# A change to a kernel

A Trainium2 kernel in raw Bass. Each change is traced through the code before it is run; then its result is given, and at the end why.

## The inputs

The reference program's inputs, by name, type and shape:

~~~text
x: float32 [64, 128, 128]
adj: float32 [64, 128, 128]
L0_gnn_W: float32 [128, 128]
L0_gnn_b: float32 [128]
L1_gnn_W1: float32 [128, 64]
L1_gnn_b1: float32 [128]
L1_gnn_W2: float32 [128, 128]
L1_gnn_b2: float32 [128]
L1_gnn_Wa: float32 [128, 128]
L1_gnn_Wd1: float32 [128, 128]
L1_gnn_bd1: float32 [128]
L1_gnn_Wd2: float32 [128, 128]
L1_gnn_bd2: float32 [128]
L2_gnn_W1: float32 [128, 128]
L2_gnn_b1: float32 [128]
L2_gnn_W2: float32 [128, 128]
L2_gnn_b2: float32 [128]
L2_gnn_W_ih: float32 [384, 128]
L2_gnn_W_hh: float32 [384, 128]
L2_gnn_b_ih: float32 [384]
L2_gnn_b_hh: float32 [384]
L3_gnn_W: float32 [256, 128]
L3_gnn_b: float32 [128]
~~~

## The kernel

This version passes the check below. Parts that the changes do not touch are left out, as marked.

~~~python
from contextlib import ExitStack
import numpy as np
import concourse.bass as bass
from concourse import mybir
F32 = mybir.dt.float32
BF16 = mybir.dt.bfloat16
I32 = mybir.dt.int32
ALU = mybir.AluOpType
ACT = mybir.ActivationFunctionType
AX = mybir.AxisListType
B, N, D = 64, 128, 128
NG = 64
# ... lines 13 to 21 stand in the diff
STEPS = G * UNROLL
NO_SLOT = 200.0
CUTOFF = 5.0
WIDTH = np.float32(CUTOFF) / np.float32(NG - 1)
COEFF = float(np.float32(-0.5) / (WIDTH * WIDTH))
LN2 = float(np.log(2.0))
SOFT_MAX = 20.0
EXP_MAX = float(np.exp(SOFT_MAX))
LN_EPS = 1e-5
# ... lines 31 to 36 stand in the diff
def active(h, n):
    return not isinstance(h, int) or 0 <= h < n
def group_steps(eng, body, depth, head=6):
# ... lines 40 to 46 left out
def chunk_steps(eng, step, depth):
    for k in range(UNROLL):
        step(0, k, k)
    with eng.Fori(1, G) as m:
        for k in range(UNROLL):
            step(m, k, m * UNROLL + k)
    for k in range(depth):
        step(G, k, STEPS + k)
def graph_steps(eng, body, depth):
    for t in range(4):
        body(t, t % 2)
    with eng.Fori(0, (B - 4) // 2) as i:
        for u in range(2):
# ... lines 60 to 65 stand in the diff
def carries():
    side = [None] * UNROLL
    for k in reversed(range(UNROLL)):
# ... lines 69 to 75 stand in the diff
    ctx = ExitStack()
    with ctx:
        def sb(name, shape, dt=F32):
            return ctx.enter_context(nc.sbuf_tensor(name, shape, dt))
        def sem(name):
            return ctx.enter_context(nc.semaphore(name))
        X = sb("X", [128, B * D])
        AT = sb("AT", [128, B * N])
        YR = sb("YR", [128, 2, B * N])
        Y, R = YR[:, 0, :], YR[:, 1, :]
        RANK = sb("RANK", [128, B * N], BF16)
        IOTA = sb("IOTA", [128, (NS + 4) * N], BF16)
        WT = sb("WT", [128, NW, 128])
        W0 = sb("W0", [128, 128])
        W3 = sb("W3", [128, 2, 128])
        ident = sb("ident", [128, 128])
# ... lines 92 to 97 stand in the diff
        STATB = sb("STATB", [128, 2, GB * 8 + 16])
# ... lines 99 to 105 stand in the diff
        b1c, b2c, bd1c, m1c = (COLB[:, k:k + 1] for k in range(4))
        brz = COLB[:, 4:6]
        bin_, bhn = COLB[:, 6:7], COLB[:, 9:10]
        offc = COLB[:, 10:11]
        bih, bhh = COLB[:, 4:7], COLB[:, 7:10]
        DEG, LNS, LNB = STAT[:, 0, :], STAT[:, 1, :], STAT[:, 2, :]
        def bank(k, n=1):
            return PS[:, k * 512:(k + n) * 512]
        class Carve:
            def __init__(self):
                self.at = 0
# ... lines 117 to 123 stand in the diff
        def by4(ap):
            return ap.rearrange("p (b n) -> p b n", b=GB)
# ... lines 126 to 130 left out
        s_gp = sem("gpsimd_constants")
# ... lines 132 to 140 left out
        s_rank = sem("rank_counted")
        s_rks = sem("rank_stored")
# ... lines 143 to 171 left out
        s_io = sem("iota_moved")
# ... lines 173 to 176 left out
        s_l3 = {n: sem(f"l3_{n}") for n in ("ac0", "ac1", "act", "ac", "oh", "c1", "r1", "c2", "c3",
                                            "z", "acc", "fold", "x")}
        s_l3r = sem("l3_relu")
        s_l3p = sem("l3_remainders")
        s_gl = {n: sem(f"l3g_{n}") for n in ("ac", "act", "acs", "sh", "oh", "c1", "r1", "c2", "c3", "z",
# ... lines 182 to 187 stand in the diff
            eng.sem_inc(s_passed, 1)
        c = Carve()
# ... lines 190 to 193 left out
        ADJ = [c(GC), c(GC)]
        MASK = [c(GC // 2, BF16), c(GC // 2, BF16)]
# ... lines 196 to 198 left out
        HB = [c(GC), c(GC)]
        TB = [c(GC), c(GC)]
        XB = [c(GC), c(GC)]
        UB = [c(GC), c(GC)]
        VB = [c(GC), c(GC)]
        RZ = [c(2 * GC), c(2 * GC)]
# ... lines 205 to 212 left out
        GS = [c(CC), c(CC)]
        HS = c(10 * N).rearrange("p (s i) -> p s i", i=N)
# ... lines 215 to 240 stand in the diff
                    one_round(r)
                    if last_dma:
# ... lines 243 to 248 stand in the diff
            def load_adj(t, u):
                if not active(t, G):
# ... lines 251 to 262 left out
            def save_ac(base):
                def step(m, k, t):
                    h = t - 1
                    if not active(h, STEPS):
                        return
                    sp.wait_ge(s_zc, due(h + 1, base))
                    sp.dma_start(acD[bass.ds(h + base, 1)].rearrange("c h w -> (c h) w"),
                                 ZC[0:NG + 1:NG, :]).then_inc(s_acd, 16)
                return step
            chunk_steps(sp, save_ac(0), 1)
# ... lines 273 to 279 stand in the diff
            sp.wait_ge(s_phase, 30)
            sp.drain().then_inc(s_phase, 1)
# ... lines 282 to 307 left out
        def _(pool):
            nc.gpsimd.memset(ident[:, :], 0.0).then_inc(s_gp, 1)
            nc.gpsimd.memset(identb[:, :], 0.0).then_inc(s_gp, 1)
            nc.gpsimd.memset(upto[:, :], 0.0).then_inc(s_gp, 1)
            nc.gpsimd.memset(ones[:, :], 1.0).then_inc(s_gp, 1)
            nc.gpsimd.memset(MLN2[:, :], -LN2).then_inc(s_gp, 1)
            nc.gpsimd.memset(PINF[:, :], -0.5).then_inc(s_gp, 1)
# ... lines 315 to 321 stand in the diff
                                    base=0, pattern=[[-1, 128]], channel_multiplier=1).then_inc(s_gp, 1)
            nc.gpsimd.affine_select(out=upto[:, :], in_=upto[:, :], compare_op=ALU.is_gt, fill=1.0,
                                    base=0, pattern=[[1, 128]], channel_multiplier=-1).then_inc(s_gp, 1)
            for at, n in ((0, NS), (NS, 4)):
# ... lines 326 to 336 stand in the diff
            pool.wait_ge(s_phase, 5)
            def ln_root(layer, add_bias=None):
# ... lines 339 to 359 left out
            def weigh(base, rbase):
                def step(m, k, t):
                    if not active(t, STEPS):
                        return
                    u = k % 2
                    b, slot, split = place(m, k)
                    if slot == 0 or split:
                        b2, q = (b + 1, 2 * k // BPG + 1) if split else (b, 2 * k // BPG)
                        pool.wait_ge(s_gp2, due((b2 - 1) * BPG, base * 2))
                        pool.sem_inc(s_passed, 1)
                        nc.gpsimd.tensor_copy(RF[q % 2], R[:, gsl(b2, 128)]).then_inc(s_rf, 1)
                    pool.wait_ge(s_oh, due(t + 1, base))
                    pool.wait_ge(s_z, due(t - 1, base))
                    pool.sem_inc(s_passed, 1)
                    nc.gpsimd.tensor_tensor(slots_of(PA[u], split), slots_of(OH[u], split),
                                            spread(AT, b, split), ALU.mult).then_inc(s_pa, 1)
                    pool.wait_ge(s_pa, due(t + 1, base))
                    pool.wait_ge(s_gp2, due(2 * (t - 1), base * 2))
                    nc.gpsimd.tensor_tensor(PA2[u], PA[u], PA[u], ALU.mult).then_inc(s_pa2, 1)
                return step
# ... lines 380 to 386 stand in the diff
                if active(t, G):
                    pool.wait_ge(s_p5[6], due(t - 1))
                    nc.gpsimd.tensor_tensor(by4(XB[u]), by4(X[:, gsl(t)]),
                                            ROWB[:, 1:2, :].to_broadcast([128, GB, 128]), ALU.add)\
# ... lines 391 to 397 left out
            def blend(t, u):
                h = t - 1
                if active(h, G):
# ... lines 401 to 406 left out
                    nc.gpsimd.tensor_tensor(UB[v], UB[v], RZ[v][:, GC:2 * GC], ALU.mult).then_inc(s_p8[7], 1)
                    pool.wait_ge(s_p8[7], due(h + 1))
                    nc.gpsimd.tensor_tensor(UB[v], UB[v], NB_[v], ALU.add).then_inc(s_p8[8], 1)
# ... lines 410 to 415 stand in the diff
            many = pool.value_load(FLAG[0:1, 0:1], min_val=0, max_val=1)
            with pool.If(many > 0):
                pool.nop()
            with pool.Else():
                def remainders(t, u):
                    if active(t, B):
# ... lines 422 to 427 left out
                        nc.gpsimd.tensor_tensor(PARTS[u][:, 2], REM[u], PARTS[u][:, 1], ALU.subtract)\
                          .then_inc(s_l3["c3"], 1)
                graph_steps(pool, remainders, 0)
            pool.drain().then_inc(s_phase, 1)
# ... lines 432 to 438 stand in the diff
                    nc.vector.reduce_sum(DEG[:, bass.ds(t * GB, GB)], by4(ADJ[u]), AX.X).then_inc(s_deg, 1)
                    dve.wait_ge(s_at, due(t + 1))
                    dve.wait_ge(s_rank, due(t - 1))
                    nc.vector.tensor_scalar(MASK[u], AT[:, gsl(t)], 0.0, None, ALU.not_equal).then_inc(s_mask, 1)
# ... lines 443 to 445 left out
                if active(h, G):
                    dve.wait_ge(s_rank, due(h + 1))
                    dve.wait_ge(s_mask, due(h * 2 + 2))
                    nc.vector.tensor_tensor(RANK[:, gsl(h)], RANK[:, gsl(h)], bank(2 + (1 - u)), ALU.add)\
# ... lines 450 to 455 stand in the diff
            nc.vector.tensor_tensor(COLB[:, 4:6], COLB[:, 4:6], COLB[:, 7:9], ALU.add).then_inc(s_prep, 1)
            nc.vector.reduce_sum(SUMW2, NATW[:, W2, :], AX.X).then_inc(s_prep, 1)
            nc.vector.tensor_tensor(W3[:, 0, :], W3N[:, 0, :], W3N[:, 1, :], ALU.subtract).then_inc(s_prep, 1)
            nc.vector.tensor_copy(W3[:, 1, :], W3N[:, 1, :]).then_inc(s_prep, 1)
            dve.wait_ge(s_prep, 5)
# ... lines 461 to 470 stand in the diff
            def ln_stats(layer, t, u):
# ... lines 472 to 522 left out
            def edges1(base, rbase, general):
                def step(m, k, t):
# ... lines 525 to 561 left out
                    if active(h, STEPS):
                        pre = bank(2 if u == 0 else 6, 2)
# ... lines 564 to 572 left out
            many = dve.value_load(FLAG[0:1, 0:1], min_val=0, max_val=1)
            with dve.If(many > 0):
                with dve.Fori(1, NR) as r:
                    nc.vector.tensor_scalar(IOTA[:, :], IOTA[:, :], float(NS), None, ALU.add).then_inc(s_io, 1)
# ... lines 577 to 582 stand in the diff
                if active(t, G):
                    dve.wait_ge(s_p5[0], due(t + 1))
                    dve.wait_ge(s_p5[5], due(t - 1))
                    nc.vector.tensor_scalar(TB[u], bank(u), bd1c, SOFT_MAX, ALU.add, ALU.min).then_inc(s_p5[1], 1)
# ... lines 587 to 646 left out
            with dve.If(many > 0):
# ... lines 648 to 652 left out
                with dve.Fori(0, B) as b:
# ... lines 654 to 667 left out
                    with dve.Fori(0, NR) as r:
# ... lines 669 to 673 left out
                        nc.vector.tensor_scalar(SHR[:, :], RANK[:, gsl(b, N)], SHV[:, 0:1], None, ALU.add)\
                          .then_inc(s_gl["sh"], 1)
# ... lines 676 to 682 stand in the diff
                        dve.wait_ge(s_gl["acc"], due(n * BPG + 1))
                        nc.vector.tensor_scalar(AC[0], bank(6)[:, 0:NS], 0.0, None, ALU.max)\
# ... lines 685 to 687 left out
                        for kb in range(BPG):
                            dve.wait_ge(s_gl["z"], due(n * BPG + kb + 2))
                            dve.wait_ge(s_gl["acc"], due(n * BPG + kb + 1))
                            for q in range(4):
                                s = kb * 4 + q
                                last = nc.vector.scalar_tensor_tensor(
# ... lines 694 to 703 left out
                    nc.vector.tensor_tensor(X[:, gsl(b, D)], X[:, gsl(b, D)], ACC[0][:, 0, :], ALU.add)\
                      .then_inc(s_gl["x"], 1)
# ... lines 706 to 738 stand in the diff
                        nc.vector.tensor_tensor(a[:, 0, :], a[:, 0, :], a[:, 1, :], ALU.max)\
                          .then_inc(s_l3["fold"], 1)
                        dve.wait_ge(s_l3["fold"], due(h * 2 + 2))
                        nc.vector.tensor_tensor(X[:, gsl(h, D)], X[:, gsl(h, D)], a[:, 0, :], ALU.add)\
# ... lines 743 to 747 left out
        def _(act):
# ... lines 749 to 820 left out
            def edges1(base):
                def step(m, k, t):
                    h = t - 1
                    if active(h, STEPS):
                        u = (k - 1) % 2
                        act.wait_ge(s_z, due(h + 1, base))
                        act.wait_ge(s_acd, due(h * 16, base * 16))
                        nc.scalar.copy(ZC, bank(0)).then_inc(s_zc, 1)
                        act.wait_ge(s_pre, due(h - 1, base))
                        nc.scalar.activation(GA[u], bank(0), ACT.Square, bias=offc).then_inc(s_sq, 1)
                        act.wait_ge(s_sq, due(h + 1, base))
                        nc.scalar.activation(GA[u], GA[u], ACT.Exp, scale=COEFF).then_inc(s_g, 1)
                    e = t - 2
                    if active(e, STEPS):
                        v = k % 2
                        act.wait_ge(s_hm, due(e - 1, base))
                        act.wait_ge(s_gp2, due(2 * e + 1, base * 2))
                        nc.scalar.copy(GS[v][:, 0:HC], bank(1)).then_inc(s_gc, 1)
                        act.wait_ge(s_pre, due(e + 1, base))
                        act.wait_ge(s_wf, due(e - 1, base))
                        nc.scalar.activation(SP[v], bank(2 if v == 0 else 6, 2), ACT.Exp, bias=b1c).then_inc(s_ex, 1)
                        act.wait_ge(s_min, due(e + 1, base))
                        nc.scalar.activation(SP[v], SP[v], ACT.Ln, bias=1.0).then_inc(s_ln, 1)
                        act.wait_ge(s_gp2, due(2 * e + 2, base * 2))
                        nc.scalar.copy(GS[v][:, HC:CC], bank(1)).then_inc(s_gc, 1)
                return step
# ... lines 847 to 853 stand in the diff
                if active(t, G):
                    act.wait_ge(s_p5[1], due(t + 1))
                    nc.scalar.activation(TB[u], TB[u], ACT.Exp).then_inc(s_p5[2], 1)
# ... lines 857 to 910 left out
            many = act.value_load(FLAG[0:1, 0:1], min_val=0, max_val=1)
            with act.If(many > 0):
                act.nop()
# ... lines 914 to 932 stand in the diff
                            nc.scalar.copy(PARTS[u][:, 1], REM[u]).then_inc(s_l3["c2"], 1)
                graph_steps(act, edges3, 1)
            act.drain().then_inc(s_phase, 1)
            act.wait_ge(s_phase, 50)
# ... lines 937 to 943 stand in the diff
                    pe.wait_ge(s_at, due(t - 1))
                    for q in range(GB):
                        last = nc.tensor.transpose(bank(u)[:, q * N:(q + 1) * N], ADJ[u][:, q * N:(q + 1) * N],
                                                   ident[:, :])
                    last.then_inc(s_tp, 1)
                h = t - 1
# ... lines 950 to 958 stand in the diff
                    last = nc.tensor.transpose(bank(4 + k // GB)[:, (q - k) * 128:(q - k + 1) * 128],
                                               NATW[:, q, :], ident[:, :])
                last.then_inc(s_wt, 1)
# ... lines 962 to 969 left out
            def layer0(t, u):
                h = t - 2
                if active(h, G):
                    pe.wait_ge(s_h, due(h + 1))
                    pe.wait_ge(s_p2[1], due(h - 1))
                    for q in range(GB):
                        last = mm(bank(u)[:, q * N:(q + 1) * N], HB[u][:, q * D:(q + 1) * D],
# ... lines 977 to 1012 left out
            def edges1(base, rbase):
                def step(m, k, t):
# ... lines 1015 to 1022 left out
                    if active(e, STEPS):
# ... lines 1024 to 1038 left out
                        for q in range(2):
                            last = mm(bank((2 if v == 0 else 6) + q), WT[q * NG:(q + 1) * NG, W1, :],
# ... lines 1041 to 1052 left out
                    if active(f, STEPS):
                        filters(1).then_inc(s_wf, 1)
                return step
# ... lines 1056 to 1062 stand in the diff
                if active(t, G):
                    pe.wait_ge(s_p5[4], due(t - 1))
                    mm(bank(u), WT[:, WD1, :], Y[:, gsl(t)], start=True, stop=True).then_inc(s_p5[0], 1)
                h = t - 2
                if active(h, G):
                    pe.wait_ge(s_p5[4], due(h + 1))
                    pe.wait_ge(s_p5[6], due(h - 1))
                    for q in range(GB):
                        last = mm(bank(2 + u)[:, q * D:(q + 1) * D], TB[u][:, q * N:(q + 1) * N], WT[:, WD2, :],
# ... lines 1072 to 1174 left out
            with pe.Else():
                def edges3(t, u):
                    if active(t, B):
# ... lines 1178 to 1180 left out
                        nc.tensor.transpose(bank(6 + u)[:, 0:NS], ACT_[u][0:NS, :], ident[0:NS, 0:NS])\
                            .then_inc(s_l3["act"], 1)
                    h = t - 1
                    if active(h, B):
# ... lines 1185 to 1195 stand in the diff
            pe.wait_ge(s_phase, 50)
_INS = ['x', 'adj', 'L0_gnn_W', 'L0_gnn_b', 'L1_gnn_W1', 'L1_gnn_b1', 'L1_gnn_W2', 'L1_gnn_b2', 'L1_gnn_Wa',
        'L1_gnn_Wd1', 'L1_gnn_bd1', 'L1_gnn_Wd2', 'L1_gnn_bd2', 'L2_gnn_W1', 'L2_gnn_b1', 'L2_gnn_W2',
        'L2_gnn_b2', 'L2_gnn_W_ih', 'L2_gnn_W_hh', 'L2_gnn_b_ih', 'L2_gnn_b_hh', 'L3_gnn_W', 'L3_gnn_b']
def kernel(**inputs):
# ... lines 1201 to 1203 left out
    arrays, io = {}, {}
    for name in _INS:
        a = np.ascontiguousarray(inputs[name])
        arrays[name + "_dram"] = a
        io[name] = nc.dram_tensor(name + "_dram", a.shape, mybir.dt.from_np(a.dtype), kind="ExternalInput").ap()
    io["out"] = nc.dram_tensor("out_dram", (B, N, D), F32, kind="ExternalOutput").ap()
# ... lines 1210 to 1212 left out
~~~

## The check

Each version is built for the chip and then run in the instruction-level simulator with its race detector on. The run must end, and the outputs must be finite and agree with the reference within bounds. A version can fail by a data race, a semaphore race, a deadlock, NaN or inf, wrong values, a read of memory that it has not written, or a refusal by the build. The simulator fills memory that was never written with NaN and refuses most reads of bytes that still belong to an earlier tile.

## Change 1, to the kernel above

~~~diff
--- before.py
+++ after.py
@@ -13,9 +13,12 @@
 GB = 4
 G = B // GB
 GC = GB * D
-NS = 16
+NS = 12
+NS3 = 20
+LATE = NS3 - NS
 NR = -(-N // NS)
 BPG = NS // 4
+BPG3 = NS3 // 4
 CC = 2 * GC
 HC = GC
 UNROLL = GB * BPG // 2
@@ -31,6 +34,7 @@
 DEG_EPS = 1e-8
 WA, W1, W2, WD1, WD2, M1, M2, IH, HH = 0, 1, 2, 3, 4, 5, 6, 7, 10
 NW = 13
+WORK_SIZE = 12900
 LOADS = 26
 def due(value, base=0):
     return 0 if isinstance(value, int) and value <= 0 else value + base
@@ -60,6 +64,14 @@
             body(i * 2 + (4 + u), u)
     for t in range(B, B + depth):
         body(t, t % 2)
+def late_steps(eng, body):
+    for t in range(8):
+        body(t, t % 2, t % 4)
+    with eng.Fori(0, (G - 8) // 4) as i:
+        for k in range(4):
+            body(i * 4 + (8 + k), k % 2, k)
+    for t in range(G, G + 6):
+        body(t, t % 2, t % 4)
 def place(m, k):
     j = 2 * k
     return m * GB + j // BPG, 4 * (j % BPG), j % BPG == BPG - 1
@@ -69,7 +81,8 @@
         _, slot, split = place(0, k)
         if slot or split:
             after_ = side[k + 1] if k + 1 < UNROLL else None
-            side[k] = 0 if split else 9 if after_ == 0 else 0
+            after_split = k > 0 and place(0, k - 1)[2]
+            side[k] = 0 if split else 9 if after_ == 0 or after_split else 0
     return side
 CARRY = carries()
 def build(nc, io):
@@ -92,6 +105,16 @@
         identb = sb("identb", [128, 128], BF16)
         upto = sb("upto", [128, 128], BF16)
         ones = sb("ones", [128, NG])
+        onesb = sb("onesb", [128, 128], BF16)
+        OV = sb("OV", [128, B])
+        OVB = sb("OVB", [128, B], BF16)
+        OFFE = sb("OFFE", [128, B])
+        OFFI = sb("OFFI", [128, B])
+        ACL = sb("ACL", [128, B * LATE])
+        IOTAC = sb("IOTAC", [128, N])
+        NEGC = sb("NEGC", [1, GC], BF16)
+        CS = sb("CS", [128, LATE])
+        B2R = sb("B2R", [128, N])
         ROWB = sb("ROWB", [128, 4, 128])
         COLB = sb("COLB", [128, 16])
         STAT = sb("STAT", [128, 3, B])
@@ -99,7 +122,7 @@
         ONE = sb("ONE", [1, 128])
         MX = sb("MX", [128, 24])
         FLAG = sb("FLAG", [1, 8], I32)
-        WORK = sb("WORK", [128, 14000])
+        WORK = sb("WORK", [128, WORK_SIZE])
         PS = ctx.enter_context(nc.psum_tensor("PS", [128, 8 * 512], F32))
         acD = nc.dram_tensor("ac_slots", (NR * STEPS, 2, HC), F32, kind="Internal").ap()
         ac_rows = acD.rearrange("c h w -> (c h w)").rearrange("(g s i) -> g s i", s=NS, i=N)
@@ -117,7 +140,7 @@
             def __call__(self, words, dt=F32):
                 a = WORK[:, self.at:self.at + words]
                 self.at += words
-                assert self.at <= 14000, self.at
+                assert self.at <= WORK_SIZE, self.at
                 return a if dt == F32 else a.bitcast(dt)
         def gsl(t, k=GC):
             return bass.ds(t * k, k)
@@ -182,6 +205,11 @@
                                              "acc", "fold", "x")}
         s_out = sem("out_stored")
         s_flag = sem("flag_made")
+        s_off = sem("late_offsets")
+        s_ladj = [sem("late_adj0"), sem("late_adj1")]
+        s_late = {n: sem(f"late_{n}") for n in (
+            "edge", "ri", "rib", "ofb", "ag", "ags", "ma", "rk", "pa", "pa2", "z", "sm", "sq", "g", "rit", "ritc",
+            "d1", "d", "pre", "gath", "acv", "acl", "ex", "mn", "ln", "sp", "wf", "m1", "m2", "y", "ya", "b2")}
         def leave_round(eng, r):
             eng.drain().then_inc(s_gen, 1)
             eng.wait_ge(s_gen, due(r * 5))
@@ -215,26 +243,43 @@
         YT = c(N)
         RF = [c(128), c(128)]
         c = Carve()
-        OH3 = [c(NS * N // 2, BF16).rearrange("p (s i) -> p s i", i=N) for _ in range(2)]
+        LADJ = [c(GC), c(GC)]
+        RI = [c(GC) for _ in range(4)]
+        RIT = [c(GC) for _ in range(4)]
+        UPTO = c(GC)
+        OFB = [c(GC // 2, BF16) for _ in range(2)]
+        RIB = [c(GC // 2, BF16) for _ in range(2)]
+        AGS = [c(GC), c(GC)]
+        MA = [c(GC // 2, BF16) for _ in range(2)]
+        LPA = [c(GC), c(GC)]
+        LPA2 = [c(GC), c(GC)]
+        LGA = c(GC)
+        LSP = [c(GC), c(GC)]
+        LM = c(GC)
+        LD1 = c(GB * LATE)
+        LD = [c(GB * LATE), c(GB * LATE)]
+        c = Carve()
+        OH3 = [c(NS3 * N // 2, BF16).rearrange("p (s i) -> p s i", i=N) for _ in range(2)]
         PARTS = [c(3 * D, BF16).rearrange("p (k w n) -> p k w n", k=3, w=2) for _ in range(2)]
         REM = [c(2 * D).rearrange("p (w n) -> p w n", w=2) for _ in range(2)]
         ACT_ = [c(N), c(N)]
         AC = [c(NS), c(NS)]
         ACC = [c(GC).rearrange("p (s o) -> p s o", o=D) for _ in range(2)]
-        MSG = [[c(GC).rearrange("p (s o) -> p s o", o=D) for _ in range(BPG - 1)] for _ in range(2)]
+        MSG = [[c(GC).rearrange("p (s o) -> p s o", o=D) for _ in range(BPG3 - 1)] for _ in range(2)]
         SHR = c(N // 2, BF16)
         SHV = c(1)
+        IOTA3 = c(NS3 * N // 2, BF16).rearrange("p (s i) -> p s i", i=N)
         def spread(ap, b, split):
             if split:
                 return ap[:, bass.ds(b * N, 2 * N)].rearrange("p (g a i) -> p g a i", g=2, a=1)\
                     .to_broadcast([128, 2, 4, N])
             return ap[:, gsl(b, N)].rearrange("p (a i) -> p a i", a=1).to_broadcast([128, 8, N])
         def spread_rank(b):
-            return RANK[:, gsl(b, N)].rearrange("p (a i) -> p a i", a=1).to_broadcast([128, NS, N])
+            return RANK[:, gsl(b, N)].rearrange("p (a i) -> p a i", a=1).to_broadcast([128, NS3, N])
         def slots_of(ap, split):
             return ap.rearrange("p (g s i) -> p g s i", g=2, i=N) if split else \
                 ap.rearrange("p (s i) -> p s i", i=N)
-        def general_rounds(eng, one_round, last_dma=False):
+        def general_rounds(eng, one_round, late, last_dma=False):
             many = eng.value_load(FLAG[0:1, 0:1], min_val=0, max_val=1)
             with eng.If(many > 0):
                 with eng.Fori(1, NR) as r:
@@ -243,6 +288,12 @@
                         eng.wait_ge(s_acd, due((r + 1) * (16 * STEPS)))
                         eng.sem_inc(s_passed, 1)
                     leave_round(eng, r)
+            with eng.Else():
+                late_steps(eng, late)
+        def slot_adj(v, b, s):
+            return AC[v][:, s:s + 1] if s < NS else ACL[:, bass.ds(b * LATE + (s - NS), 1)]
+        def g4(ap, q):
+            return ap[:, q * N:(q + 1) * N]
         block = ctx.enter_context(nc.Block())
         @block.sync
         def _(sp):
@@ -273,7 +324,12 @@
             sp.wait_ge(s_acd, 16 * STEPS)
             sp.drain().then_inc(s_phase, 1)
             sp.wait_ge(s_phase, 20)
-            general_rounds(sp, lambda r: chunk_steps(sp, save_ac(r * STEPS), 1), last_dma=True)
+            def late(t, u, r4):
+                if active(t, G):
+                    sp.wait_ge(s_late["ag"], due(t - 1))
+                    sp.dma_start(by4(LADJ[u]), io["adj"][bass.ds(t * GB, GB), :, :]
+                                 .rearrange("b i j -> i b j")).then_inc(s_ladj[u], 16)
+            general_rounds(sp, lambda r: chunk_steps(sp, save_ac(r * STEPS), 1), late, last_dma=True)
             sp.drain().then_inc(s_phase, 1)
             sp.wait_ge(s_phase, 25)
             sp.drain().then_inc(s_phase, 1)
@@ -315,7 +371,8 @@
             nc.gpsimd.memset(MX[:, :], 0.0).then_inc(s_gp, 1)
             nc.gpsimd.memset(COLB[:, 11:16], -0.5).then_inc(s_gp, 1)
             nc.gpsimd.memset(ONE[:, :], 1.0).then_inc(s_gp, 1)
-            pool.wait_ge(s_gp, 9)
+            nc.gpsimd.memset(onesb[:, :], 1.0).then_inc(s_gp, 1)
+            pool.wait_ge(s_gp, 10)
             nc.gpsimd.affine_select(out=ident[:, :], in_=ident[:, :], compare_op=ALU.not_equal, fill=1.0,
                                     base=0, pattern=[[-1, 128]], channel_multiplier=1).then_inc(s_gp, 1)
             nc.gpsimd.affine_select(out=identb[:, :], in_=identb[:, :], compare_op=ALU.not_equal, fill=1.0,
@@ -326,11 +383,18 @@
                 nc.gpsimd.iota(IOTA[:, at * N:(at + n) * N].rearrange("p (s i) -> p s i", i=N),
                                pattern=[[1, n], [0, N]], base=1, channel_multiplier=0,
                                allow_small_or_imprecise_dtypes=True).then_inc(s_gp, 1)
+            nc.gpsimd.iota(IOTAC[:, :], pattern=[[1, N]], base=1, channel_multiplier=0,
+                           allow_small_or_imprecise_dtypes=True).then_inc(s_gp, 1)
+            nc.gpsimd.iota(NEGC[0:1, :].rearrange("p (g c) -> p g c", g=GB), pattern=[[0, GB], [-1, N]],
+                           base=-(NS + 1), channel_multiplier=0, allow_small_or_imprecise_dtypes=True)\
+              .then_inc(s_gp, 1)
+            nc.gpsimd.iota(CS[:, :], pattern=[[-1, LATE]], base=0, channel_multiplier=1,
+                           allow_small_or_imprecise_dtypes=True).then_inc(s_gp, 1)
             for h in range(2):
-                pool.wait_ge(s_gp, 14 + h)
+                pool.wait_ge(s_gp, 18 + h)
                 nc.gpsimd.iota(offc[h * NG:(h + 1) * NG, :], pattern=[[0, 1]], base=0, channel_multiplier=1,
                                allow_small_or_imprecise_dtypes=True).then_inc(s_gp, 1)
-            pool.wait_ge(s_gp, 16)
+            pool.wait_ge(s_gp, 20)
             pool.wait_ge(s_d0, 1)
             nc.gpsimd.tensor_tensor(DEG, DEG, PINF, ALU.pow).then_inc(s_d0, 1)
             pool.drain().then_inc(s_phase, 1)
@@ -380,7 +444,17 @@
             chunk_steps(pool, weigh(0, 0), 0)
             pool.drain().then_inc(s_phase, 1)
             pool.wait_ge(s_phase, 20)
-            general_rounds(pool, lambda r: chunk_steps(pool, weigh(r * STEPS, r * B), 0))
+            def late(t, u, r4):
+                h = t - 3
+                if active(h, G):
+                    v = 1 - u
+                    pool.wait_ge(s_late["pa"], due(h + 1))
+                    pool.wait_ge(s_late["gath"], due(h - 1))
+                    nc.gpsimd.tensor_tensor(LPA2[v], LPA[v], LPA[v], ALU.mult).then_inc(s_late["pa2"], 1)
+                if active(t, G):
+                    pool.wait_ge(s_late["edge"], due(2 * (t + 1)))
+                    nc.gpsimd.tensor_tensor(RI[r4], RI[r4], UPTO, ALU.mult).then_inc(s_late["ri"], 1)
+            general_rounds(pool, lambda r: chunk_steps(pool, weigh(r * STEPS, r * B), 0), late)
             pool.drain().then_inc(s_phase, 1)
             pool.wait_ge(s_phase, 25)
             def xb1(t, u):
@@ -410,6 +484,9 @@
             group_steps(pool, blend, 1)
             pool.drain().then_inc(s_phase, 1)
             pool.wait_ge(s_phase, 40)
+            for at in range(0, NS3, 4):
+                nc.gpsimd.iota(IOTA3[:, at:at + 4, :], pattern=[[1, 4], [0, N]], base=at + 1,
+                               channel_multiplier=0, allow_small_or_imprecise_dtypes=True).then_inc(s_io, 1)
             group_steps(pool, ln_root(3), 0)
             pool.drain().then_inc(s_phase, 1)
             pool.wait_ge(s_phase, 45)
@@ -432,7 +509,7 @@
             pool.wait_ge(s_phase, 50)
         @block.vector
         def _(dve):
-            dve.wait_ge(s_gp, 16)
+            dve.wait_ge(s_gp, 20)
             def ranks(t, u):
                 if active(t, G):
                     dve.wait_ge(s_adj[u], (t - u) * 8 + 16)
@@ -450,6 +527,8 @@
                       .then_inc(s_rks, 1)
                     nc.vector.reduce_max(MX[0:1, bass.ds(h, 1)], PS[0:1, (3 - u) * 512:(4 - u) * 512], AX.X)\
                       .then_inc(s_rks, 1)
+                    nc.vector.tensor_scalar(OV[:, bass.ds(h * GB, GB)], bank(4 + (1 - u))[:, 0:GB], -float(NS), 0.0,
+                                            ALU.add, ALU.max).then_inc(s_rks, 1)
             group_steps(dve, ranks, 1)
             nc.vector.tensor_scalar(offc, offc, -float(WIDTH), None, ALU.mult).then_inc(s_prep, 1)
             dve.wait_ge(s_w, 16 * LOADS)
@@ -461,10 +540,20 @@
             nc.vector.scalar_tensor_tensor(b2c, SUMW2, -LN2, b2c, ALU.mult, ALU.add).then_inc(s_prep, 1)
             dve.wait_ge(s_deg, G)
             nc.vector.tensor_scalar(DEG, DEG, DEG_EPS, None, ALU.add).then_inc(s_d0, 1)
-            dve.wait_ge(s_rks, 2 * G)
-            nc.vector.reduce_max(MX[0:1, G:G + 1], MX[0:1, 0:G], AX.X).then_inc(s_flag, 1)
+            dve.wait_ge(s_rks, 3 * G)
+            nc.vector.tensor_copy(OVB[:, :], OV[:, :]).then_inc(s_off, 1)
+            dve.wait_ge(s_off, 2)
+            nc.vector.tensor_copy(OFFI[:, :], bank(7)[:, 0:B]).then_inc(s_off, 1)
+            nc.vector.tensor_tensor(OFFE[:, :], bank(7)[:, 0:B], OV[:, :], ALU.subtract).then_inc(s_off, 1)
+            dve.wait_ge(s_off, 4)
+            nc.vector.reduce_max(MX[0:1, G + 1:G + 2], OFFI[0:1, :], AX.X).then_inc(s_flag, 1)
             dve.wait_ge(s_flag, 1)
-            nc.vector.tensor_scalar(FLAG[0:1, 0:1], MX[0:1, G:G + 1], float(NS) + 0.5, None, ALU.is_gt)\
+            nc.vector.tensor_scalar(MX[0:1, G:G + 1], MX[0:1, G + 1:G + 2], float(NS3 - N), None, ALU.add)\
+              .then_inc(s_flag, 1)
+            dve.wait_ge(s_flag, 2)
+            nc.vector.reduce_max(MX[0:1, G + 2:G + 3], MX[0:1, 0:G + 1], AX.X).then_inc(s_flag, 1)
+            dve.wait_ge(s_flag, 3)
+            nc.vector.tensor_scalar(FLAG[0:1, 0:1], MX[0:1, G + 2:G + 3], float(NS3) + 0.5, None, ALU.is_gt)\
               .then_inc(s_flag, 1)
             dve.drain().then_inc(s_phase, 1)
             dve.wait_ge(s_phase, 5)
@@ -577,6 +666,70 @@
                     dve.wait_ge(s_io, r)
                     chunk_steps(dve, edges1(r * STEPS, (r * 2) * G, True), 4)
                     leave_round(dve, r)
+            with dve.Else():
+                nc.vector.tensor_scalar(LM[:, 0:N], ident[:, :], b2c, None, ALU.mult).then_inc(s_late["b2"], 1)
+                def late(t, u, r4):
+                    v = 1 - u
+                    h = t - 6
+                    if active(h, G):
+                        dve.wait_ge(s_late["y"], due(h + 1))
+                        nc.vector.tensor_tensor(Y[:, gsl(h)], Y[:, gsl(h)], bank(1), ALU.add)\
+                          .then_inc(s_late["ya"], 1)
+                    h = t - 5
+                    if active(h, G):
+                        dve.wait_ge(s_late["wf"], due(h + 1))
+                        dve.wait_ge(s_late["b2"], 3)
+                        dve.wait_ge(s_late["y"], due(h))
+                        nc.vector.tensor_tensor(by4(LM), by4(bank(7)), B2R[:, :].rearrange("p (a n) -> p a n", a=1)
+                                                .to_broadcast([128, GB, N]), ALU.add).then_inc(s_late["m1"], 1)
+                        dve.wait_ge(s_late["m1"], due(h + 1))
+                        dve.wait_ge(s_late["gath"], due(h + 1))
+                        nc.vector.tensor_tensor(LM, LM, bank(6), ALU.mult).then_inc(s_late["m2"], 1)
+                    h = t - 4
+                    if active(h, G):
+                        dve.wait_ge(s_late["ex"], due(h + 1))
+                        nc.vector.tensor_scalar(LSP[u], LSP[u], EXP_MAX, None, ALU.min).then_inc(s_late["mn"], 1)
+                    h = t - 2
+                    if active(h, G):
+                        dve.wait_ge(s_late["rk"], due(h + 1))
+                        dve.wait_ge(s_late["ags"], due(h + 1))
+                        dve.wait_ge(s_late["z"], due(h - 1))
+                        dve.wait_ge(s_late["sm"], due(h - 1))
+                        dve.wait_ge(s_late["pa2"], due(h - 1))
+                        nc.vector.scalar_tensor_tensor(LPA[u], bank(2), 0.0, AGS[u], ALU.is_equal, ALU.mult)\
+                          .then_inc(s_late["pa"], 1)
+                    h = t - 3
+                    if active(h, G):
+                        offs, adj_c = (bank(5)[:, k:k + GB].rearrange("p (g a) -> p g a", a=1)
+                                       .to_broadcast([128, GB, LATE]) for k in (GB, 0))
+                        d1, d = (a.rearrange("p (g s) -> p g s", g=GB) for a in (LD1, LD[v]))
+                        dve.wait_ge(s_late["sm"], due(h + 1))
+                        dve.wait_ge(s_late["d"], due(h))
+                        nc.vector.tensor_tensor(d1, CS[:, :].rearrange("p (a s) -> p a s", a=1)
+                                                .to_broadcast([128, GB, LATE]), offs, ALU.is_equal)\
+                          .then_inc(s_late["d1"], 1)
+                        dve.wait_ge(s_late["d1"], due(h + 1))
+                        dve.wait_ge(s_late["acv"], due(h - 1))
+                        nc.vector.tensor_tensor(d, d1, adj_c, ALU.mult).then_inc(s_late["d"], 1)
+                    h = t - 1
+                    if active(h, G):
+                        dve.wait_ge(s_late["ags"], due(h + 1))
+                        dve.wait_ge(s_late["rk"], due(h - 1))
+                        nc.vector.tensor_scalar(MA[v], AGS[v], 0.0, None, ALU.not_equal).then_inc(s_late["ma"], 1)
+                    h = t - 4
+                    if active(h, G):
+                        dve.wait_ge(s_late["ln"], due(h + 1))
+                        nc.vector.scalar_tensor_tensor(LSP[u], bank(4), b1c, LSP[u], ALU.add, ALU.max)\
+                          .then_inc(s_late["sp"], 1)
+                    if active(t, G):
+                        c_ = IOTAC[:, :].rearrange("p (a n) -> p a n", a=1).to_broadcast([128, GB, N])
+                        lo, hi = (o[:, bass.ds(t * GB, GB)].rearrange("p (g a) -> p g a", a=1)
+                                  .to_broadcast([128, GB, N]) for o in (OFFE, OFFI))
+                        dve.wait_ge(s_late["rit"], due(t - 3))
+                        nc.vector.tensor_tensor(by4(RI[r4]), c_, lo, ALU.is_gt).then_inc(s_late["edge"], 1)
+                        dve.wait_ge(s_late["ri"], due(t))
+                        nc.vector.tensor_tensor(by4(UPTO), c_, hi, ALU.is_le).then_inc(s_late["edge"], 1)
+                late_steps(dve, late)
             dve.drain().then_inc(s_phase, 1)
             dve.wait_ge(s_phase, 25)
             def nodes1(t, u):
@@ -676,7 +829,7 @@
                         dve.wait_ge(s_gl["sh"], due(b * (2 * NR + 1) + r * 2 + 5))
                         dve.wait_ge(s_gl["z"], due(n * BPG + 1))
                         nc.vector.tensor_tensor(
-                            OH3[0], SHR[:, :].rearrange("p (a i) -> p a i", a=1).to_broadcast([128, NS, N]),
+                            OH3[0][:, 0:NS, :], SHR[:, :].rearrange("p (a i) -> p a i", a=1).to_broadcast([128, NS, N]),
                             IOTA[:, 0:NS * N].rearrange("p (s i) -> p s i", i=N), ALU.is_equal)\
                           .then_inc(s_gl["oh"], 1)
                         dve.wait_ge(s_gl["act"], due(n + 2))
@@ -706,33 +859,32 @@
             with dve.Else():
                 def edges3(t, u):
                     if active(t, B):
-                        dve.wait_ge(s_l3["z"], due((t - 1) * BPG))
-                        nc.vector.tensor_tensor(OH3[u], spread_rank(t), IOTA[:, 0:NS * N]
-                                                .rearrange("p (s i) -> p s i", i=N), ALU.is_equal)\
+                        dve.wait_ge(s_l3["z"], due((t - 1) * BPG3))
+                        nc.vector.tensor_tensor(OH3[u], spread_rank(t), IOTA3, ALU.is_equal)\
                           .then_inc(s_l3["oh"], 1)
                         dve.wait_ge(s_l3["act"], due(t + 1))
-                        dve.wait_ge(s_l3r, due((t - 1) * (BPG - 1)))
+                        dve.wait_ge(s_l3r, due((t - 1) * (BPG3 - 1)))
                         nc.vector.tensor_scalar(AC[u], bank(6 + u)[:, 0:NS], 0.0, None, ALU.max)\
                           .then_inc(s_l3["ac"], 1)
                     h = t - 1
                     if active(h, B):
                         v = 1 - u
                         a, msg = ACC[v], MSG[v]
-                        for kb in range(1, BPG - 1):
-                            dve.wait_ge(s_l3r, due(h * (BPG - 1) + kb + 1))
+                        for kb in range(1, BPG3 - 1):
+                            dve.wait_ge(s_l3r, due(h * (BPG3 - 1) + kb + 1))
                             if kb > 1:
-                                dve.wait_ge(s_l3["acc"], due(h * (BPG - 1) + kb - 1))
+                                dve.wait_ge(s_l3["acc"], due(h * (BPG3 - 1) + kb - 1))
                             nc.vector.tensor_tensor(a, msg[0] if kb == 1 else a, msg[kb], ALU.max)\
                               .then_inc(s_l3["acc"], 1)
-                        dve.wait_ge(s_l3["z"], due(h * BPG + BPG))
-                        dve.wait_ge(s_l3["acc"], due(h * (BPG - 1) + BPG - 2))
+                        dve.wait_ge(s_l3["z"], due(h * BPG3 + BPG3))
+                        dve.wait_ge(s_l3["acc"], due(h * (BPG3 - 1) + BPG3 - 2))
                         for q in range(4):
-                            s = (BPG - 1) * 4 + q
+                            s = (BPG3 - 1) * 4 + q
                             last = nc.vector.scalar_tensor_tensor(
-                                a[:, q, :], bank(BPG - 1)[:, q * D:(q + 1) * D], AC[v][:, s:s + 1], a[:, q, :],
+                                a[:, q, :], bank(BPG3 - 1)[:, q * D:(q + 1) * D], slot_adj(v, h, s), a[:, q, :],
                                 ALU.mult, ALU.max)
                         last.then_inc(s_l3["acc"], 1)
-                        dve.wait_ge(s_l3["acc"], due((h + 1) * (BPG - 1)))
+                        dve.wait_ge(s_l3["acc"], due((h + 1) * (BPG3 - 1)))
                         nc.vector.tensor_tensor(a[:, 0:2, :], a[:, 0:2, :], a[:, 2:4, :], ALU.max)\
                           .then_inc(s_l3["fold"], 1)
                         dve.wait_ge(s_l3["fold"], due(h * 2 + 1))
@@ -847,7 +999,49 @@
             chunk_steps(act, edges1(0), 3)
             act.drain().then_inc(s_phase, 1)
             act.wait_ge(s_phase, 20)
-            general_rounds(act, lambda r: chunk_steps(act, edges1(r * STEPS), 3))
+            def late(t, u, r4):
+                v = 1 - u
+                if isinstance(t, int) and t == 0:
+                    act.wait_ge(s_late["b2"], 2)
+                    nc.scalar.copy(B2R[:, :], bank(7)[:, 0:N]).then_inc(s_late["b2"], 1)
+                h = t - 4
+                if active(h, G):
+                    act.wait_ge(s_late["pre"], due(h + 1))
+                    act.wait_ge(s_late["wf"], due(h - 1))
+                    nc.scalar.activation(LSP[u], bank(4), ACT.Exp, bias=b1c).then_inc(s_late["ex"], 1)
+                h = t - 1
+                if active(h, G):
+                    act.wait_ge(s_late["ag"], due(h + 1))
+                    act.wait_ge(s_late["pa"], due(h - 1))
+                    nc.scalar.copy(AGS[v], bank(0)).then_inc(s_late["ags"], 1)
+                h = t - 4
+                if active(h, G):
+                    act.wait_ge(s_late["mn"], due(h + 1))
+                    nc.scalar.activation(LSP[u], LSP[u], ACT.Ln, bias=1.0).then_inc(s_late["ln"], 1)
+                h = t - 3
+                if active(h, G):
+                    act.wait_ge(s_late["z"], due(h + 1))
+                    act.wait_ge(s_late["pre"], due(h))
+                    nc.scalar.activation(LGA[0:NG, :], bank(3)[0:NG, :], ACT.Square, bias=offc[0:NG, :])\
+                      .then_inc(s_late["sq"], 1)
+                    act.wait_ge(s_late["sq"], due(h + 1))
+                    nc.scalar.activation(LGA[0:NG, :], LGA[0:NG, :], ACT.Exp, scale=COEFF)\
+                      .then_inc(s_late["g"], 1)
+                    act.wait_ge(s_late["rit"], due(h + 1))
+                    act.wait_ge(s_late["y"], due(h - 3))
+                    nc.scalar.copy(RIT[(r4 - 3) % 4], bank(1)).then_inc(s_late["ritc"], 1)
+                if active(t, G):
+                    act.wait_ge(s_late["rk"], due(t - 1))
+                    nc.scalar.copy(by4(OFB[u]), OFFE[:, bass.ds(t * GB, GB)].rearrange("p (g a) -> p g a", a=1)
+                                   .to_broadcast([128, GB, N])).then_inc(s_late["ofb"], 1)
+                    act.wait_ge(s_late["ri"], due(t + 1))
+                    nc.scalar.copy(RIB[u], RI[r4]).then_inc(s_late["rib"], 1)
+                h = t - 4
+                if active(h, G):
+                    act.wait_ge(s_late["acv"], due(h + 1))
+                    nc.scalar.activation(ACL[:, gsl(h, GB * LATE)], bank(5)[:, 16:16 + GB * LATE], ACT.Relu)\
+                      .then_inc(s_late["acl"], 1)
+            general_rounds(act, lambda r: chunk_steps(act, edges1(r * STEPS), 3), late)
             act.drain().then_inc(s_phase, 1)
             act.wait_ge(s_phase, 25)
             def nodes1(t, u):
@@ -914,19 +1108,19 @@
             with act.Else():
                 def edges3(t, u):
                     if active(t, B):
-                        act.wait_ge(s_l3["z"], due((t - 1) * BPG))
+                        act.wait_ge(s_l3["z"], due((t - 1) * BPG3))
                         nc.scalar.copy(PARTS[u][:, 0], YR[:, :, gsl(t, 128)]).then_inc(s_l3["c1"], 1)
                     h = t - 1
-                    for kb in range(BPG - 1):
+                    for kb in range(BPG3 - 1):
                         if active(h, B):
                             v = 1 - u
                             act.wait_ge(s_l3["ac"], due(h + 1))
-                            act.wait_ge(s_l3["z"], due(h * BPG + kb + 1))
-                            act.wait_ge(s_l3["acc"], due((h - 1) * (BPG - 1)))
+                            act.wait_ge(s_l3["z"], due(h * BPG3 + kb + 1))
+                            act.wait_ge(s_l3["acc"], due((h - 1) * (BPG3 - 1)))
                             for q in range(4):
                                 s = kb * 4 + q
                                 last = nc.scalar.activation(MSG[v][kb][:, q, :], bank(kb)[:, q * D:(q + 1) * D],
-                                                            ACT.Relu, scale=AC[v][:, s:s + 1])
+                                                            ACT.Relu, scale=slot_adj(v, h, s))
                             last.then_inc(s_l3r, 1)
                         if kb == 1 and active(t, B):
                             act.wait_ge(s_l3["r1"], due(t + 1))
@@ -937,7 +1131,7 @@
         @block.tensor
         def _(pe):
             mm = nc.tensor.matmul
-            pe.wait_ge(s_gp, 16)
+            pe.wait_ge(s_gp, 20)
             def ranks(t, u):
                 if active(t, G):
                     pe.wait_ge(s_adj[u], (t - u) * 8 + 16)
@@ -950,9 +1144,16 @@
                 if active(h, G):
                     v = 1 - u
                     pe.wait_ge(s_mask, due(h * 2 + 1))
-                    pe.wait_ge(s_rks, due((h - 1) * 2))
-                    mm(bank(2 + v), upto[:, :], MASK[v], start=True, stop=True).then_inc(s_rank, 1)
+                    pe.wait_ge(s_rks, due((h - 1) * 3))
+                    mm(bank(2 + v), upto[:, :], MASK[v], start=True, stop=True)
+                    for q in range(GB):
+                        last = mm(bank(4 + v)[:, q:q + 1], g4(MASK[v], q), onesb[:, 0:1], start=(q == 0), stop=True,
+                                  skip_group_check=True)
+                    last.then_inc(s_rank, 1)
             group_steps(pe, ranks, 1)
+            pe.wait_ge(s_off, 1)
+            mm(bank(7)[:, 0:B], upto[:, :], OVB[:, :], start=True, stop=True).then_inc(s_off, 1)
+            pe.wait_ge(s_off, 4)
             pe.wait_ge(s_w, 16 * LOADS)
             for k in range(0, NW, GB):
                 for q in range(k, min(k + GB, NW)):
@@ -1056,7 +1257,95 @@
             chunk_steps(pe, edges1(0, 0), 3)
             pe.drain().then_inc(s_phase, 1)
             pe.wait_ge(s_phase, 20)
-            general_rounds(pe, lambda r: chunk_steps(pe, edges1(r * STEPS, r * B), 3))
+            def late(t, u, r4):
+                v = 1 - u
+                if isinstance(t, int) and t == 0:
+                    pe.wait_ge(s_late["b2"], 1)
+                    mm(PS[0:NG, 7 * 512:7 * 512 + N], ones[:, :], LM[:, 0:N], start=True, stop=True)
+                    mm(PS[NG:128, 7 * 512:7 * 512 + N], ones[:, :], LM[:, 0:N], start=True, stop=True)\
+                        .then_inc(s_late["b2"], 1)
+                h = t - 4
+                if active(h, G):
+                    pe.wait_ge(s_late["g"], due(h + 1))
+                    pe.wait_ge(s_late["sp"], due(h))
+                    mm(bank(4), WT[0:NG, W1, :], LGA[0:NG, :], start=True, stop=True).then_inc(s_late["pre"], 1)
+                h = t - 5
+                if active(h, G):
+                    pe.wait_ge(s_late["sp"], due(h + 1))
+                    pe.wait_ge(s_late["b2"], 3)
+                    pe.wait_ge(s_late["m1"], due(h))
+                    for q in range(GB):
+                        last = mm(g4(bank(7), q), g4(LSP[v], q), WT[:, W2, :], start=(q == 0), stop=True,
+                                  skip_group_check=True)
+                    last.then_inc(s_late["wf"], 1)
+                h = t - 6
+                if active(h, G):
+                    pe.wait_ge(s_late["m2"], due(h + 1))
+                    pe.wait_ge(s_late["ritc"], due(min(h + 3, G) if isinstance(t, int) else h + 3))
+                    for q in range(GB):
+                        last = mm(g4(bank(1), q), g4(LM, q), g4(RIT[(r4 - 6) % 4], q), start=(q == 0), stop=True,
+                                  skip_group_check=True)
+                    last.then_inc(s_late["y"], 1)
+                h = t - 3
+                if active(h, G):
+                    pe.wait_ge(s_late["pa"], due(h + 1))
+                    pe.wait_ge(s_late["sq"], due(h))
+                    mm(PS[0:NG, 3 * 512:4 * 512], ones[:, :], LPA[v], start=True, stop=True).then_inc(s_late["z"], 1)
+                    pe.wait_ge(s_late["d"], due(h))
+                    pe.wait_ge(s_late["acl"], due(h - 1))
+                    for q in range(GB):
+                        mm(bank(5)[:, q:q + 1], g4(LPA[v], q), ones[:, 0:1], start=(q == 0), stop=True,
+                           skip_group_check=True)
+                    for q in range(GB):
+                        last = mm(bank(5)[:, GB + q:GB + q + 1], g4(RI[(r4 - 3) % 4], q),
+                                  OFFE[:, bass.ds(h * GB + q, 1)], start=False, stop=True, skip_group_check=True)
+                    last.then_inc(s_late["sm"], 1)
+                h = t - 4
+                if active(h, G):
+                    pe.wait_ge(s_late["pa2"], due(h + 1))
+                    pe.wait_ge(s_late["m2"], due(h))
+                    for q in range(GB):
+                        last = mm(g4(bank(6), q), g4(LPA2[u], q), R[:, bass.ds(h * GC + q * D, D)], start=(q == 0),
+                                  stop=True, skip_group_check=True)
+                    last.then_inc(s_late["gath"], 1)
+                h = t - 2
+                if active(h, G):
+                    pe.wait_ge(s_late["ma"], due(h + 1))
+                    pe.wait_ge(s_late["ofb"], due(h + 1))
+                    pe.wait_ge(s_late["rib"], due(h + 1))
+                    pe.wait_ge(s_late["pa"], due(h))
+                    mm(bank(2), upto[:, :], MA[u], start=True, stop=True, skip_group_check=True)
+                    mm(bank(2), onesb[0:1, :], NEGC[0:1, :], start=False, stop=True, skip_group_check=True)
+                    for q in range(GB):
+                        last = mm(g4(bank(2), q), g4(OFB[u], q), g4(RIB[u], q), start=False, stop=True,
+                                  skip_group_check=True)
+                    last.then_inc(s_late["rk"], 1)
+                h = t - 1
+                if active(h, G):
+                    pe.wait_ge(s_ladj[v], (h - v) * 8 + 16)
+                    pe.wait_ge(s_late["ri"], due(h + 1))
+                    pe.wait_ge(s_late["ags"], due(h))
+                    for q in range(GB):
+                        last = mm(g4(bank(0), q), g4(LADJ[v], q), g4(RI[(r4 - 1) % 4], q), start=(q == 0), stop=True,
+                                  skip_group_check=True)
+                    last.then_inc(s_late["ag"], 1)
+                h = t - 3
+                if active(h, G):
+                    pe.wait_ge(s_late["ya"], due(h - 2))
+                    pe.wait_ge(s_late["ritc"], due(h))
+                    for q in range(GB):
+                        last = nc.tensor.transpose(g4(bank(1), q), g4(RI[(r4 - 3) % 4], q), ident[:, :])
+                    last.then_inc(s_late["rit"], 1)
+                h = t - 4
+                if active(h, G):
+                    pe.wait_ge(s_late["d"], due(min(h + 2, G) if isinstance(t, int) else h + 2))
+                    pe.wait_ge(s_late["acl"], due(h))
+                    pe.wait_ge(s_late["ritc"], due(h + 1))
+                    for q in range(GB):
+                        last = mm(bank(5)[:, 16 + q * LATE:16 + (q + 1) * LATE], g4(RIT[r4], q),
+                                  LD[u][:, q * LATE:(q + 1) * LATE], start=(q == 0), stop=True, skip_group_check=True)
+                    last.then_inc(s_late["acv"], 1)
+            general_rounds(pe, lambda r: chunk_steps(pe, edges1(r * STEPS, r * B), 3), late)
             pe.drain().then_inc(s_phase, 1)
             pe.wait_ge(s_phase, 25)
             def nodes1(t, u):
@@ -1185,11 +1474,11 @@
                         v = 1 - u
                         pe.wait_ge(s_l3["oh"], due(h + 1))
                         pe.wait_ge(s_l3["c3"], due(h + 1))
-                        for kb in range(BPG):
-                            if kb < BPG - 1:
-                                pe.wait_ge(s_l3r, due((h - 1) * (BPG - 1) + kb + 1))
+                        for kb in range(BPG3):
+                            if kb < BPG3 - 1:
+                                pe.wait_ge(s_l3r, due((h - 1) * (BPG3 - 1) + kb + 1))
                             else:
-                                pe.wait_ge(s_l3["acc"], due(h * (BPG - 1)))
+                                pe.wait_ge(s_l3["acc"], due(h * (BPG3 - 1)))
                             slots(PARTS[v], OH3[v], bank(kb), kb).then_inc(s_l3["z"], 1)
                 graph_steps(pe, edges3, 1)
             pe.drain().then_inc(s_phase, 1)
~~~

### Trace

1. Hunks in order.
- Constants: `NS = 12`, `NS3 = 20`, `LATE = 8`; so BPG = 3, BPG3 = 5, NR = 11, UNROLL = 6, STEPS = 96.
- New `late_steps`; `carries` gains `after_split`.
- New SBUF tensors (`onesb`, `OV`, `OVB`, `OFFE`, `OFFI`, `ACL`, `IOTAC`, `NEGC`, `CS`, `B2R`); WORK shrinks to 12900 words; `s_off`, `s_ladj`, `s_late` are added.
- A new late carve, wider L3 carve, `IOTA3`; `general_rounds` gets an Else.
- SP late adjacency loads; Pool constants, `s_gp` 16 to 20, late products, `IOTA3` fill.
- DVE: `OV` and `s_rks` 3 per group, offsets, flag, late stage; edges3 with BPG3.
- ACT and PE: late stages on banks 0 to 7, five L3 blocks, bank 4 included.

2. SBUF bytes per partition. Large arrays: X 32768, AT 32768, YR 65536, RANK 16384, IOTA 16·128·2 = 4096, WT 6656, W0 512, W3 1024, ident 512, identb/upto/ones 768: 161024. New: 256+256+128+256+256+2048+512+1024+32+512 = 5280. ROWB 2048, COLB 64, STAT 768, STATB 384, ONE 512, MX 96, FLAG 32: 3904. WORK 51600. Sum 221808. The former sum is 221808 − 5280 + 1024 + 4400 = 221952. The Trainium skill gives 224 KiB active, about 208 KiB after a DMA scratch; 221952 exceeds the latter yet built, so that reserve did not bind here, and the new sum is 144 bytes smaller.

3. Carves. Late: 1024+2048+2048+512+512+512+1024+512+1024+1024+512+1024+512+32+64 = 12384, under 12900. L3: 2560+768+512+256+24+1024+4096+64+1+1280 = 10585. The other carves are partly left out.

4. Constants on Pool: 10 memsets, 3 affine_selects, 2+3 iotas = 18, matching `18 + h`, then 20. `upto[p,f]` is 1 for f ≤ p, so `upto`ᵀ·v is a suffix sum and partition 0 holds the total. That agrees with `OFFI[0:1, :]` in the flag: total − 108 > 20.5 means total > 128.

5. Ranks. PE's `last.then_inc(s_rank, 1)` follows both the rank matmul and four one-column sums in bank 4+v. Does MASK get overwritten early? DVE waits `s_rank` t−1, which now covers the sums. PE waits `(h - 1) * 3`, hence both reads of h−2 and its OV. The first column's start clears bits in the bank; the other columns overwrite. `s_off`: DVE 1, PE 2, DVE 3 and 4; PE holds the weight transposes, which reach bank 7, at `pe.wait_ge(s_off, 4)`. The flag chain waits at 1, 2, 3; MX index 18 is below 24.

6. Late arithmetic. RI[i,c] is 1 for OFFE < c ≤ OFFI. Bank 0 gives adj[i(c), j]. Bank 2 sums suffix rank − 13 − c0 + OFFE, zero exactly at rank 12 + (c0 + 1 − OFFE). Values stay at or below 140 in magnitude, exact in bf16. CS is c0 − s, so d1 selects c0 = OFFE + s. Empty columns have AGS = 0 and zero RIT rows, so they add nothing. B2R is a broadcast of b2c through `ones` into partitions 0–63 and 64–127. Matmul operand dtypes pair fp32 with fp32, bf16 with bf16.

7. Bank 1 is shared by `rit` and `y`. At trip t, y(t−6) waits ritc ≥ t−3, so the copy of rit(t−4) is done; rit(t−3), later in the trip, waits `ya` ≥ t−5, so DVE has read y(t−6). At t = 21, h = 15 and `min(h + 3, G)` is 16, reachable.

8. Bank 5: can DVE's read of `sm` meet ACT's `acl` read? sm(h) waits acl ≥ h−1, thus acl(h−2) is over. acv(h−1) waits `d` ≥ h+1, so it starts after d(h), and acl(h−1) follows. At h = 15 the cap gives 16. The accumulate bits are cleared by each q == 0 start and nothing here depends on earlier sums. No overlap is possible.

9. Other banks. Bank 3: z waits sq(h−1). Bank 4: pre waits sp(h−1), itself after ex. Bank 6: gath waits m2(h−1). Bank 7: wf waits m1(h−1) and b2 = 3. Bank 0: ag waits ags(h−1). Bank 2: rk waits pa(h−1). Each has its other-engine reader ahead of the next write.

10. Buffers. RI slot t−4 is rewritten after rit(t−4), which follows sm, ag and, through rk's `rib` wait, ACT's copy. UPTO waits ri ≥ t. RIT waits y ≥ h−3, and acv(h−4) precedes y(h−4) on PE; the Trainium skill says matmuls start and complete in program order. LPA waits z, sm and pa2. LPA2 waits gath. LSP waits wf. LGA waits pre(h−1). LM waits y(h−1) and b2 = 3. AGS waits pa(h−2), which is behind ma through rk. LADJ waits ag ≥ t−1, and `s_ladj` reads 16, 32 and so on for alternate trips.

11. Is there a cycle in queue order? In trip t PE's gath(t−4) needs m2(t−5), DVE trip t, which needs wf(t−5) and y(t−6), both earlier on PE, and gath(t−5). rit needs ya(t−6), after y. acv(t−4) needs d(t−3): before it DVE waits ex(t−4), whose pre is PE's first work, and rk(t−2), already issued. DVE's ma(t−1) needs ags(t−1), fed by ag before rit. ACT's rib(t) needs ri(t) from Pool, fed by DVE's last edges. Trips 0–7 drop inactive parts, 8–15 loop, 16–21 drain depth 6. No cycle appears.

12. L3. acc increments: kb 1, 2, 3 plus the last = 4 = BPG3 − 1; `s_l3r` is 4 and z is 5 per graph. PE's block 4 waits acc ≥ 4h, after DVE's reading of bank 4. Slots 12–19 read ACL, written before phase 25. In `edges3` AC now has only ACT readers, covered by `s_l3r`.

13. `IOTA3` occupies words 9305–10585 and is filled after phase 40, before `ln_root(3)`. Does a phase 40–45 buffer sit there? The leading carve lines and ln code are left out; the printed RZ and UB uses end at phase 40. Readers come after Pool's `drain` and phase 45. The `s_io` increments matter only if the left-out many-branch of L3 waits on it.

14. BPG = 3 turns on split steps: k = 1 and 4 are split, and `CARRY` becomes None, 0, 9, None, 0, 9. RF parity in `weigh` is 0, 1, 2, 3, and its wait `(b2 - 1) * BPG` covers graph b2−2. The consumer of CARRY is left out. `acD` has 11·96·1024 words = 704·1536, so its view still divides.

15. Weighing: no printed line yields a fault. The unseen split carry and the `IOTA3` placement are the remaining doubts. The riskiest new access is the three-engine use of bank 5, closed by `pe.wait_ge(s_late["d"], due(min(h + 2, G) if isinstance(t, int) else h + 2))` with the `acl` waits. The forecast is a pass.

Verdict before the run: it passes the check (chance of passing: 73 in 100).

### Result

The version passed the check.

## Why change 1 passed

A near version failed with a data race:

~~~text
PsumBankConflict: PSUM bank conflict (core 0): DVE READ(PS) and the earlier Activation READ(PS) both use PSUM bank 0, partitions 0-31, and nothing orders them: the earlier instruction is Activation instruction #903 and engine DVE is only synchronized with Activation instructions through #899.
Prior Instruction I-6077 : ACT TensorCopy wait:S[late_pa]>=0 out=[dt.float32@WORK_set+6656:[[12900, 128], [1, 512]]] in=[dt.float32@PS_set:[[4096, 128], [1, 512]]]  update:S[late_ags]++1
[cut]
~~~

From that version to this one (the hunks that bear on the fault; 4 others are left out):

~~~diff
--- before.py
+++ after.py
@@ -714,7 +714,7 @@
                     h = t - 1
                     if active(h, G):
-                        dve.wait_ge(s_late["ag"], due(h + 1))
+                        dve.wait_ge(s_late["ags"], due(h + 1))
                         dve.wait_ge(s_late["rk"], due(h - 1))
-                        nc.vector.tensor_scalar(MA[v], bank(0), 0.0, None, ALU.not_equal).then_inc(s_late["ma"], 1)
+                        nc.vector.tensor_scalar(MA[v], AGS[v], 0.0, None, ALU.not_equal).then_inc(s_late["ma"], 1)
                     h = t - 4
                     if active(h, G):
@@ -1323,5 +1326,4 @@
                     pe.wait_ge(s_late["ri"], due(h + 1))
                     pe.wait_ge(s_late["ags"], due(h))
-                    pe.wait_ge(s_late["ma"], due(h))
                     for q in range(GB):
                         last = mm(g4(bank(0), q), g4(LADJ[v], q), g4(RI[(r4 - 1) % 4], q), start=(q == 0), stop=True,
~~~

Bank 0 could most easily have broken. PE's `ag` matmuls fill it, and both ACT and DVE need the result.

In the near version DVE's mask read `bank(0)` after waiting on `ag`, and on an `rk` two groups older that does not cover this group's copy. ACT's copy into AGS waits on the same `ag`, so nothing ordered the two reads. The message names ACT instruction I-6077, which reads PS from offset 0, 512 words, and writes WORK at word 6656. The late carve puts `AGS[0]` there: 1024+2048+2048+512+512+512. With `wait:S[late_pa]>=0` this is likely h = 0. The DVE instruction is cut, but is likely the MA `tensor_scalar`.

The rule is the message's: two engines using one bank and partitions must be ordered, reads included. The Trainium skill's PSUM page agrees: a ScalarE read with a VectorE read in one bank and quadrant raises the collision.

The passing lines are `dve.wait_ge(s_late["ags"], due(h + 1))` and `nc.vector.tensor_scalar(MA[v], AGS[v], 0.0, ...)`. DVE now reads the SBUF copy, and ACT is the only late reader of bank 0. PE's remaining `pe.wait_ge(s_late["ags"], due(h))` is then enough before the bank is rewritten, so the dropped `ma` wait is not needed there. AGS itself is reused only after `pa`, which follows `rk` and so `ma`.

On a chip. No chip run of this version is shown, and a pass in the simulator leaves that open.

The trace in hindsight. The forecast was right. Steps 7 to 11 carried it by tracing the late stage's banks, buffers and queue order. Step 9 closed bank 0 only as reader against next write, with `ag waits ags(h−1)`; it did not ask whether two engines read the bank at once, which is how the near version failed. Step 11 noted that ma needs ags, the closing fact, but only when looking for a cycle. Step 15 put the greatest risk in bank 5. Step 13 (what else occupies `IOTA3`'s words) and step 14 (the consumer of CARRY) rested on left-out lines; the pass settles both for the checked inputs in the simulator. The many branch is likely not exercised there, and no run of it is shown.

To carry over. When a new stage lets two engines consume one PSUM bank, check that their reads are ordered with each other, not only with the next write; here having the second engine read the first one's SBUF copy after its semaphore removed the clash.
